# A change to a kernel

A Trainium2 kernel in raw Bass. Each change is traced through the code before it is run; then its result is given, and at the end why.

## The inputs

From the reference program:

~~~python
kernel_name = 'mk_adaln_d1_jaxref_r8_9ca452'
_drawn_inputs = setup_inputs
def setup_inputs(seed: int=0):
    np.random.seed(seed)
    _w = jnp.asarray
    def _L0_attn_setup():
        import jax, jax.numpy as jnp
        import numpy as np
        B, T, C, H = (2, 256, 128, 16)
        D_K = C // H
        key = jax.random.key(seed)
        kx, kq, kk, kv, ko = jax.random.split(key, 5)
        std_qkv = (2.0 / (C + H * D_K)) ** 0.5
        std_o = (2.0 / (H * D_K + C)) ** 0.5
        return {'x': jax.random.normal(kx, (B, T, C), dtype=jnp.float32), 'Q': jax.random.normal(kq, (C, H, D_K), dtype=jnp.float32) * std_qkv, 'K': jax.random.normal(kk, (C, H, D_K), dtype=jnp.float32) * std_qkv, 'V': jax.random.normal(kv, (C, H, D_K), dtype=jnp.float32) * std_qkv, 'O': jax.random.normal(ko, (H * D_K, C), dtype=jnp.float32) * std_o}
    _L0_attn_in = _L0_attn_setup()
    def _L0_ffn_setup():
        import jax, jax.numpy as jnp
        import numpy as np
        E = 8
        K = 2
        CAP_FACTOR = 1.0
        key = jax.random.key(seed)
        ks = jax.random.split(key, 5)
        B, T, C, H = (4, 256, 128, 512)
        x = jax.random.normal(ks[0], (B, T, C), dtype=jnp.float32)
        Wr = jax.random.normal(ks[1], (C, E), dtype=jnp.float32) * 0.02
        br = jnp.zeros((E,), jnp.float32)
        W1 = jax.random.normal(ks[2], (E, C, H), dtype=jnp.float32) * 0.02
        b1 = jnp.zeros((E, H), jnp.float32)
        W2 = jax.random.normal(ks[3], (E, H, C), dtype=jnp.float32) * 0.02
        b2 = jnp.zeros((E, C), jnp.float32)
        return {'x': x, 'Wr': Wr, 'br': br, 'W1': W1, 'b1': b1, 'W2': W2, 'b2': b2}
    _L0_ffn_in = _L0_ffn_setup()
    _L0_c = _w((lambda *s: np.random.randn(*s).astype(np.float32) * 0.05)(8, 128))
    _L0_wmod = _w((lambda *s: np.random.randn(*s).astype(np.float32) * 0.05)(128, 6 * 128) * 128 ** (-0.5))
    _d = {'L0_attn_x': _L0_attn_in['x'], 'L0_attn_Q': _L0_attn_in['Q'], 'L0_attn_K': _L0_attn_in['K'], 'L0_attn_V': _L0_attn_in['V'], 'L0_attn_O': _L0_attn_in['O'], 'L0_ffn_Wr': _L0_ffn_in['Wr'], 'L0_ffn_br': _L0_ffn_in['br'], 'L0_ffn_W1': _L0_ffn_in['W1'], 'L0_ffn_b1': _L0_ffn_in['b1'], 'L0_ffn_W2': _L0_ffn_in['W2'], 'L0_ffn_b2': _L0_ffn_in['b2'], 'L0_c': _L0_c, 'L0_wmod': _L0_wmod}
    _x0 = _d['L0_attn_x']
    _d['L0_attn_x'] = jax.random.normal(jax.random.fold_in(jax.random.key(seed), 1), (8, 512, 128), dtype=_x0.dtype)
    del _x0
    return _d
def setup_inputs(seed=0):
    import zlib
    import numpy as np
    out = dict(_drawn_inputs(seed))
    spreads = {'L0_ffn_br': (0.0, 0.498), 'L0_ffn_b1': (0.0, 0.8), 'L0_ffn_b2': (0.0, 0.588)}
    factors = {'L0_ffn_Wr': 4.224, 'L0_ffn_W1': 7.452, 'L0_ffn_W2': 6.787}
    for name, (base, spread) in spreads.items():
        noise = np.random.default_rng([zlib.crc32(name.encode()), seed]).standard_normal(out[name].shape)
        drawn = base * np.exp(spread * noise) if base else spread * noise
        out[name] = jnp.asarray(drawn.astype(out[name].dtype))
    for name, factor in factors.items():
        out[name] = (out[name] * factor).astype(out[name].dtype)
    return out
~~~

## The kernel

This version passes the check below. Parts that the changes do not touch are left out, as marked.

~~~python
from contextlib import ExitStack
import concourse.bass as bass
from concourse import mybir
F32 = mybir.dt.float32
BF16 = mybir.dt.bfloat16
U32 = mybir.dt.uint32
ALU = mybir.AluOpType
ACT = mybir.ActivationFunctionType
AX = mybir.AxisListType
P = 128
B, T, C, H = 8, 512, 128, 16
D = C // H
NT = T // P
N = B * T
E = 8
FF = 512
NF = FF // P
CAP = N * 2 // E
ROW = 2 * C + 2
MOD, H2, GATE, DEST = slice(0, C), slice(C, 2 * C), 2 * C, 2 * C + 1
FAR = 1.0e6
NEG = -3.0e38
EPS = 1e-5
SCALE = float(D) ** 0.5
HALVES = 2
HH = H // HALVES
ORDER = [0, 2, 4, 6, 1, 3, 5, 7]
PARTS = 3
QROWS = PARTS * D
SROWS = PARTS * QROWS
MROW = SROWS
LROWS = SROWS + PARTS
LOADS = 16 * 2 * PARTS
KPARTS = 2 * PARTS - 1
UNITS = ([(0, p, 1) for p in range(8)] + [(1, p, 1) for p in range(8)]
         + [(2, p, 2) for p in range(0, 8, 2)] + [(3, p, 4) for p in range(0, 8, 4)])
UH = len(UNITS)
UB = HALVES * UH
GROUPS = [range(0, 4), range(4, 8), range(8, 12), range(12, 16), range(16, 20), range(20, 22)]
GB = HALVES * len(GROUPS)
SRING = 3
TRING = 3
PRING = UH // 2
FILLS = 16
ZEROS = 8
FILL_AT = [UB + 42 + 6 * i for i in range(FILLS)] + [UB + 142 + 13 * i for i in range(ZEROS)]
def width(kind):
    return T - P * kind
def group_of(u):
    return [n for n, g in enumerate(GROUPS) if u in g][0]
def ring(s, n):
    return s % n if s < UB - UB % n else s - (UB - UB % n)
def ring_before(s, n):
    for back in range(1, UB):
        if ring((s - back) % UB, n) == ring(s, n):
            return (1, s - back + UB) if s < back else (0, s - back)
SCORE, SHIFT = UB, 88
OUT = SHIFT + UB
ROUTE = OUT + UB
LAST = ROUTE + 56
def due(n, g):
    b, s = divmod(n - g, UB)
    return b if s == 0 and 0 <= b < B else None
def unit(n, g):
    b, s = divmod(n - g, UB)
    return (b, s) if 0 <= b < B else (None, None)
PV_AT = [SHIFT + g for g in (8, 12, 13, 23, 23, 25, 27, 34, 34, 44, 45, 46)]
AT = {
# ... lines 69 to 79 left out
R_LOG = 42
R_TOP1, R_LOG2, R_TOP2, R_GAP = (42, 42, 43, 43, 44), 45, (47, 47, 48, 48, 49), 50
R_SEL, R_SWAP, R_IDS, R_DEN, R_ONE, R_TWO, R_RANK = 51, 50, 54, 53, 54, 63, 54
SCATTER_AT = [ROUTE + g for g in (17, 21, 34, 34, 37, 47, 48, 52)]
M_USES = {
# ... lines 85 to 89 left out
EARLY = 29
CLEAR, ROWS_OUT, MODULATE, REST = 47, 84, 26, 50
AHEAD = ("stat1", "mean1", "dev1", "norm1", "h1_T", "h1", "q", "q1", "qr", "q2", "q3", "k", "k1", "kr", "k2", "k3",
         "qstore", "kstore", "load0")
FIRST = {"v": 28, "v_copy": 28, "load1": AT["load0"] + 1}
def place(name, b):
    if b == 0 and name in FIRST:
        return FIRST[name]
    return AT[name] + UB * b - (EARLY if b == 1 and name in AHEAD else 0)
def at(n, name):
    for b in range(B):
        if place(name, b) == n:
            return b
    return None
def m_before(name, b):
    order = list(M_USES)
    mine = (place(name, b), order.index(name))
    uses = [((place(u, v), order.index(u)), M_USES[u][0], M_USES[u][1] * v + M_USES[u][2])
            for u in order for v in range(B)]
    uses = [use for use in uses if use[0] < mine]
    return max(uses)[1:] if uses else None
def adaln_moe_kernel(nc, x, wq, wk, wv, wo, wr, br, w1, b1, w2, b2, cT, wmod, out):
    ctx = ExitStack()
    with ctx:
        def sb(name, shape, dt=F32):
            return ctx.enter_context(nc.sbuf_tensor(name, shape, dt))
        def sem(name):
            return ctx.enter_context(nc.semaphore(name))
        modd = nc.dram_tensor("mod_dram", [B, 4 * C], F32).ap()
        qd = nc.dram_tensor("q_dram", [2, PARTS, P, T], BF16).ap()
        kd = nc.dram_tensor("k_dram", [2, KPARTS, P, T], BF16).ap()
        slots = nc.dram_tensor("slots_dram", [E * CAP, ROW], F32).ap()
        picks = nc.dram_tensor("picks_dram", [2 * N, C], F32).ap()
        xall = sb("xall", [P, B, NT, C])
# ... lines 124 to 156 left out
        tokid = sb("tokid", [P, 2, NT])
# ... lines 158 to 182 left out
        on = sb("on", [P, NT, C])
# ... lines 184 to 186 left out
        rows = sb("rows", [P, 2, 2, NT, ROW])
# ... lines 188 to 205 left out
        over = sb("over", [P, 2, NT])
# ... lines 207 to 212 left out
        yout = qf[:, 5632:5632 + 2 * T].rearrange("p (a j c) -> p a j c", a=2, j=NT)
        two = kf.rearrange("p (b k j c) -> p b k j c", b=B, k=2, j=NT)
        slotin = prob[:, :, :].rearrange("p a t -> p (a t)")[:, 0:4 * NT * ROW]\
            .rearrange("p (a j c) -> p a j c", a=4, j=NT)
        dest = sb("dest", [P, 4, NT], U32)
        ps = ctx.enter_context(nc.psum_tensor("ps", [P, 8, T], F32))
        SB_, TB, OB, M = 0, SRING, SRING + TRING, SRING + TRING + 1
        mb = ps[:, M, :].bitcast(BF16)
        names = """maskrow_set x0_in x1_in x_in wqkv_in wo_in mod_w_in route_w_in b_in prefilled zeroed mod_stored modB_in
        c_exp c_set modT_mm modrow_mm mod_T mod_row mod_sgn mod_abs mod_max mod_out
        consts ident0 consts_b carry0 ones_set ones_in vpad_set
        s1_bn s1_var s1_v s1_rstd s1_norm s1_tr h1_ready
        q_mm k_mm v_mm v_copied q1 q2 q3 qr k1 k2 k3 kr v_placed
        q_stored k_stored half0_loaded0 half0_loaded1 half1_loaded0 half1_loaded1
        scored maxed n1 nr n2 n3 m_tr m_copied mrow0_in mrow1_in
        shifted expd masked pved o_copied o_tr o_rec o_norm oT_tr oT_copied proj_mm wo_ga x1_done
        s2_bn s2_var s2_v s2_rstd s2_norm h2_a h2_b rows_b h2T_tr h2T_copied logit_mm
        r_log r_top1 r_eq1 r_pick1 r_best1 r_swap r_hot1 r_log2 r_top2 r_eq2 r_pick2 r_best2 r_hot2 r_sel
        g_gap g_exp g_den g_one g_two id_set rank_mm r_rank r_carry r_prod r_myrank r_myslot
        r_over r_index scattered0 scattered1 sent_most id_next table_in
        w_in0 w_in1 slot_in0 slot_in1 slot_in2 slot_in3 slot_tr slot_T hid_mm hid_done y_mm y_add y_done dest_done
        picked0 picked1 gb_in0 gb_in1 x2_low x2 out_done""".split()
        S = {n: sem(n) for n in names}
        two_in = [sem(f"two_in{b}") for b in range(B)]
        low_in = [sem(f"low_in{b}") for b in range(0, B, 4)]
        block = ctx.enter_context(nc.Block())
        def earlier(b, back=1):
            return b >= back
        def down_bank(n, j):
            return (5, 6, 7, 4)[j] if n == 2 * E - 1 else 4 + n % 2
        @block.sync
        def _(sp):
            sp.dma_start(xall[:, 0], x[0].rearrange("(j p) c -> p j c", p=P)).then_inc(S["x0_in"], 16)
            sp.dma_start(wq_sb[:, :], wq).then_inc(S["wqkv_in"], 16)
            sp.dma_start(wk_sb[:, :], wk).then_inc(S["wqkv_in"], 16)
            sp.dma_start(wv_sb[:, :], wv).then_inc(S["wqkv_in"], 16)
            sp.dma_start(xall[:, 1], x[1].rearrange("(j p) c -> p j c", p=P)).then_inc(S["x1_in"], 16)
            sp.wait_ge(S["ones_set"], 1)
            for z in range(2):
                sp.dma_start(krows[MROW:LROWS, z].rearrange("p h (n m) -> p (h n) m", m=P),
                             onesb[0:PARTS, None, :].to_broadcast([PARTS, H * NT, P])).then_inc(S["ones_in"], 16)
            def load_rest():
                sp.dma_start(xall[:, 2:B], x[2:B].rearrange("b (j p) c -> p b j c", p=P)).then_inc(S["x_in"], 16)
                sp.dma_start(wo_sb[:, :], wo).then_inc(S["wo_in"], 16)
                sp.dma_start(wr_sb[:, :], wr).then_inc(S["route_w_in"], 16)
                sp.dma_start(br_sb[:, :], br.partition_broadcast(P)).then_inc(S["route_w_in"], 16)
                sp.dma_start(b1_sb[:, :], b1).then_inc(S["b_in"], 16)
                sp.dma_start(b2_sb[:, :, :], b2.partition_broadcast(P)).then_inc(S["b_in"], 16)
            def store_modulation():
                sp.wait_ge(S["mod_out"], 3)
                sp.dma_start(modd, mrow).then_inc(S["mod_stored"], 16)
            def load_modulation():
                sp.wait_ge(S["mod_stored"], 16)
                sp.dma_start(modB[:, :, :], modd.partition_broadcast(P)).then_inc(S["modB_in"], 16)
            def store_queries(b):
                if earlier(b, 2):
                    for half in range(HALVES):
                        sp.wait_ge(S[f"half{half}_loaded{b % 2}"], LOADS * (b // 2))
                for a in range(PARTS):
                    sp.wait_ge(S[f"q{a + 1}"], b + 1)
                    sp.dma_start(qd[b % 2, a], qpart[:, a]).then_inc(S["q_stored"], 16)
            def store_keys(b):
                if earlier(b, 2):
                    for half in range(HALVES):
                        sp.wait_ge(S[f"half{half}_loaded{b % 2}"], LOADS * (b // 2))
                for a in range(PARTS):
                    sp.wait_ge(S[f"k{a + 1}"], b + 1)
                    for i in range(a, KPARTS, PARTS):
                        sp.dma_start(kd[b % 2, i], kpart[:, a]).then_inc(S["k_stored"], 16)
# ... lines 282 to 294 left out
            def load_maxima(b, half):
                par, heads = b % 2, slice(half * HH, (half + 1) * HH)
                sp.wait_ge(S["m_copied"], 2 * b + half + 1)
                for i in range(PARTS):
                    sp.dma_start(qrows[MROW + i:MROW + i + 1, par, heads],
                                 mT[i * HH:(i + 1) * HH, half]).then_inc(S[f"mrow{half}_in"], 16)
            def load_gb(b):
                if earlier(b, 2):
                    sp.wait_ge(S[f"scattered{b % 2}"], 16 * 2 * NT * (b // 2))
                else:
                    sp.wait_ge(S["modB_in"], 16)
                sp.dma_start(rows[:, b % 2, :, :, MOD].rearrange("p k j c -> p (k j) c"),
                             modB[:, b, None, 3 * C:4 * C].to_broadcast([P, 2 * NT, C]))\
                  .then_inc(S[f"gb_in{b % 2}"], 16)
            def copy_row(b):
                sp.wait_ge(S["h2_b"], b + 1)
                if earlier(b, 2):
                    sp.wait_ge(S[f"scattered{b % 2}"], 16 * 2 * NT * (b // 2))
                sp.dma_start(rows[:, b % 2, 1, :, H2], rows[:, b % 2, 0, :, H2]).then_inc(S["rows_b"], 16)
# ... lines 314 to 350 left out
            def load_slots(n):
                if n >= 4:
                    sp.wait_ge(S["y_done"], NT * (n - 3))
                    sp.wait_ge(S["dest_done"], n - 3)
                sp.dma_start(slotin[:, n % 4], slots[n * T:(n + 1) * T, :].rearrange("(j p) c -> p j c", p=P))\
                  .then_inc(S[f"slot_in{n % 4}"], 16)
            def load_expert(e):
                if e >= 2:
                    sp.wait_ge(S["y_mm"], 2 * e - 2)
                sp.dma_start(w1_sb[:, e % 2], w1[e]).then_inc(S[f"w_in{e % 2}"], 16)
                sp.dma_start(w2_sb[:, e % 2], w2[e].rearrange("(k p) c -> p k c", p=P)).then_inc(S[f"w_in{e % 2}"], 16)
            sp.wait_ge(S["o_copied"], 2 * B)
            load_expert(0)
            load_expert(1)
            for par in range(2):
                sp.wait_ge(S[f"scattered{par}"], 16 * 2 * NT * (B // 2))
            for n in range(2 * E):
                load_slots(n)
                if n >= 4 and n % 2 == 0:
                    load_expert(n // 2)
            pv = picks.rearrange("(k b p j) c -> b k p j c", k=2, b=B, p=P)
            for k, e in ((0, E - 1), (1, E)):
                for par in range(2):
                    sp.wait_ge(S[f"picked{par}"], 16 * NT * e)
                for b in range(B):
                    sp.dma_start(two[:, b, k], pv[b, k]).then_inc(two_in[b] if k else low_in[b // 4], 16)
            for b in range(B):
                sp.wait_ge(S["x2"], b + 1)
                sp.dma_start(out[b].rearrange("(j p) c -> p j c", p=P), xall[:, b]).then_inc(S["out_done"], 16)
            sp.wait_ge(S["out_done"], 16 * B)
        @block.tensor
        def _(pe):
            mm = nc.tensor.matmul
            def idle_products(n, bank):
                for _ in range(n):
                    mm(ps[:, bank, :], onesb[:, :], onesb[:, None, :].to_broadcast([P, T // P, P]), start=True, stop=True)
            pe.wait_ge(S["ones_set"], 1)
            idle_products(10, SB_)
            pe.wait_ge(S["mod_w_in"], 32)
            pe.wait_ge(S["c_set"], 3)
            for j, z in enumerate((0, 1, 3, 4)):
                last = mm(ps[:, M, j * B:(j + 1) * B], wmod_sb[:, z * C:(z + 1) * C], csilu[:, :],
                          start=True, stop=True)
            last.then_inc(S["modT_mm"], 1)
            idle_products(7, SB_)
            pe.wait_ge(S["mod_T"], 4)
            pe.wait_ge(S["consts"], 7)
            pe.wait_ge(S["wqkv_in"], 48)
            def modulation_rows():
                mm(ps[0:B, OB, :], csilu[:, :], wmod_sb[:, 2 * C:6 * C], start=True, stop=True)\
                    .then_inc(S["modrow_mm"], 1)
            def m_free(name, b):
                use = m_before(name, b)
                if use:
                    pe.wait_ge(S[use[0]], use[1])
            def h1_T(b):
                pe.wait_ge(S["s1_norm"], NT * (b + 1))
                m_free("h1_T", b)
                for j in range(NT):
                    last = nc.tensor.transpose(ps[:, M, j * P:(j + 1) * P], l1[:, j, :], ident[:, :])
                last.then_inc(S["s1_tr"], 1)
            def queries(b):
                pe.wait_ge(S["h1_ready"], b + 1)
                m_free("q", b)
                mm(ps[:, M, :], wq_sb[:, :], h1T[:, :], start=True, stop=True).then_inc(S["q_mm"], 1)
            def keys(b):
                m_free("k", b)
                mm(ps[:, M, :], wk_sb[:, :], h1T[:, :], start=True, stop=True).then_inc(S["k_mm"], 1)
            def value_rows(b):
                m_free("v", b)
                for j in range(NT):
                    last = mm(ps[:, M, j * P:(j + 1) * P], h1T[:, j * P:(j + 1) * P], wv_sb[:, :],
                              start=True, stop=True)
                last.then_inc(S["v_mm"], 1)
            def maxima_T(b, half):
                pe.wait_ge(S["n3"], 2 * b + half + 1)
                m_free(f"m{half}", b)
                for j in range(NT):
                    last = nc.tensor.transpose(mb[0:PARTS * HH, j * P:(j + 1) * P],
                                               mparts[:, half, j].rearrange("p a h -> p (a h)"), identb[:, :])
                last.then_inc(S["m_tr"], 1)
# ... lines 432 to 487 left out
            def sums_T(b, half):
                pe.wait_ge(S["o_copied"], 2 * b + half + 1)
                m_free(f"o{half}_T", b)
                for j in range(NT):
                    last = nc.tensor.transpose(ps[:, M, j * P:(j + 1) * P], oS[:, half, j * P:(j + 1) * P],
                                               ident[:, :])
                last.then_inc(S["o_tr"], 1)
            def heads_T(b):
                pe.wait_ge(S["o_norm"], 4 * b + 4)
                m_free("o_T", b)
                for j in range(NT):
                    last = nc.tensor.transpose(ps[:, M, j * P:(j + 1) * P], on[:, j, :], ident[:, :])
                last.then_inc(S["oT_tr"], 1)
            def project(b):
                pe.wait_ge(S["wo_ga"], b + 1)
                pe.wait_ge(S["oT_copied"], b + 1)
                m_free("proj", b)
                for j in range(NT):
                    last = mm(ps[:, M, j * P:(j + 1) * P], oT[:, j * P:(j + 1) * P], wo_ga[:, :],
                              start=True, stop=True)
                last.then_inc(S["proj_mm"], 1)
            def h2_T(b):
                pe.wait_ge(S["s2_norm"], NT * (b + 1))
                m_free("h2_T", b)
                for j in range(NT):
                    last = nc.tensor.transpose(ps[:, M, j * P:(j + 1) * P], l2[:, j, :], ident[:, :])
                last.then_inc(S["h2T_tr"], 1)
            def logits(b):
                if not earlier(b):
                    pe.wait_ge(S["route_w_in"], 32)
                pe.wait_ge(S["h2T_copied"], b + 1)
                m_free("logit", b)
                for j in range(NT):
                    last = mm(ps[:, M, j * E:(j + 1) * E], h2T[:, j * P:(j + 1) * P], wr_sb[:, :],
                              start=True, stop=True)
                last.then_inc(S["logit_mm"], 1)
            def ranks(b):
                pe.wait_ge(S["r_sel"], b + 1)
                m_free("rank", b)
                for j in range(NT + 1):
                    reg = ps[:, M, j * E:(j + 1) * E]
                    for k in range(j):
                        last = mm(reg, onesb[:, :], sel[:, k, :], start=(k == 0), stop=(j == NT and k == j - 1))
                    if j < NT:
                        last = mm(reg, upper[:, :], sel[:, j, :], start=(j == 0), stop=True)
                last.then_inc(S["rank_mm"], 1)
# ... lines 534 to 593 left out
            def up(n):
                if n % 2 == 0:
                    pe.wait_ge(S[f"w_in{n // 2 % 2}"], 32 * (n // 4 + 1))
                pe.wait_ge(S["slot_T"], n + 1)
                for k in range(NF):
                    if n:
                        pe.wait_ge(S["hid_done"], NF * (n - 1) + k + 1)
                    mm(ps[:, k, :], w1_sb[:, n // 2 % 2, k * P:(k + 1) * P], slotT[:, n % 2, :],
                       start=True, stop=True).then_inc(S["hid_mm"], 1)
            def slots_T(n):
                pe.wait_ge(S[f"slot_in{n % 4}"], 16 * (n // 4 + 1))
                if n:
                    pe.wait_ge(S["slot_T"], n)
                for j in range(NT):
                    last = nc.tensor.transpose(ps[:, 6, j * P:(j + 1) * P], slotin[:, n % 4, j, H2], ident[:, :])
                last.then_inc(S["slot_tr"], 1)
            def down(n):
                pe.wait_ge(S["hid_done"], NF * (n + 1))
                if n >= 2:
                    pe.wait_ge(S["y_add"], n - 1)
                for j in range(NT):
                    for k in range(NF):
                        last = mm(ps[:, down_bank(n, j), j * P:(j + 1) * P], hid[:, n % 2, k, j * P:(j + 1) * P],
                                  w2_sb[:, n // 2 % 2, k, :], start=(k == 0), stop=(k == NF - 1))
                    if n == 2 * E - 1 or j == NT - 1:
                        last.then_inc(S["y_mm"], 1)
# ... lines 620 to 642 left out
        def _(act):
# ... lines 644 to 648 left out
            def h1_copy(b):
                if not earlier(b):
                    act.wait_ge(S["mod_T"], 4)
                act.wait_ge(S["s1_tr"], b + 1)
                fn(h1T[:, :], ps[:, M, :], ACT.Identity, bias=saT[:, b:b + 1],
                   scale=caT[:, b:b + 1]).then_inc(S["h1_ready"], 1)
            def first_part(b, z, part):
                act.wait_ge(S[z + "_mm"], b + 1)
                if earlier(b):
                    act.wait_ge(S[z + "_stored"], 16 * (PARTS if z == "q" else KPARTS) * b)
                fn(part[:, 0, :], ps[:, M, :], ACT.Copy).then_inc(S[z + "1"], 1)
            def second_part(b, z, z32, part):
                act.wait_ge(S[z + "r"], b + 1)
                if earlier(b):
                    act.wait_ge(S[z + "_stored"], 16 * (PARTS if z == "q" else KPARTS) * b)
                fn(part[:, 1, :], z32[:, :], ACT.Copy).then_inc(S[z + "2"], 1)
            def copy_values(b):
                act.wait_ge(S["v_mm"], b + 1)
                if earlier(b):
                    act.wait_ge(S["v_placed"], b)
                fn(vtmp[:, :, :], ps[:, M, :].rearrange("p (j c) -> p j c", j=NT), ACT.Copy)\
                    .then_inc(S["v_copied"], 1)
            def modulation_copy():
                act.wait_ge(S["modrow_mm"], 1)
                fn(mrow, ps[0:B, OB, :], ACT.Copy).then_inc(S["mod_row"], 1)
            def copy_maxima(b, half):
                act.wait_ge(S["m_tr"], 2 * b + half + 1)
                if earlier(b):
                    act.wait_ge(S[f"mrow{half}_in"], 48 * b)
                fn(mT[:, half, :], mb[0:PARTS * HH, 0:T], ACT.Copy).then_inc(S["m_copied"], 1)
# ... lines 679 to 691 left out
            def copy_sums(b, half):
                act.wait_ge(S["pved"], GB * b + len(GROUPS) * (half + 1))
                if earlier(b):
                    act.wait_ge(S["o_tr"], 2 * b + half - 1)
                fn(oS[:, half, :], ps[:, OB, :], ACT.Copy).then_inc(S["o_copied"], 1)
            def copy_heads(b):
                act.wait_ge(S["oT_tr"], b + 1)
                if earlier(b):
                    act.wait_ge(S["proj_mm"], b)
                fn(oT[:, :], ps[:, M, :], ACT.Copy).then_inc(S["oT_copied"], 1)
            def h2_copy(b):
                act.wait_ge(S["h2T_tr"], b + 1)
                if earlier(b):
                    act.wait_ge(S["logit_mm"], b)
                fn(h2T[:, :], ps[:, M, :], ACT.Identity, bias=sbT[:, b:b + 1],
                   scale=cbT[:, b:b + 1]).then_inc(S["h2T_copied"], 1)
            def gate_exp(b):
                act.wait_ge(S["g_gap"], b + 1)
                if earlier(b):
                    act.wait_ge(S["g_two"], b)
                fn(gexp[:, :], gap[:, :], ACT.Exp).then_inc(S["g_exp"], 1)
# ... lines 713 to 776 left out
            def gelu(n, q, e):
                if not earlier(n):
                    act.wait_ge(S["b_in"], 32)
                if earlier(n, 2):
                    act.wait_ge(S["y_mm"], n - 1)
                for k in range(NF):
                    act.wait_ge(S["hid_mm"], NF * n + k + 1)
                    fn(hid[:, q % 2, k, :], ps[:, k, :], ACT.Gelu,
                       bias=b1_sb[:, bass.ds(NF * e + k, 1)]).then_inc(S["hid_done"], 1)
# ... lines 786 to 788 left out
        def _(dve):
            tt, ts, red = nc.vector.tensor_tensor, nc.vector.tensor_scalar, nc.vector.tensor_reduce
            stt, cp = nc.vector.scalar_tensor_tensor, nc.vector.tensor_copy
            def modulation_columns():
                dve.wait_ge(S["c_exp"], 1)
                ts(csig[:, :], csig[:, :], 1.0, None, ALU.add).then_inc(S["c_set"], 1)
                dve.wait_ge(S["c_set"], 1)
                nc.vector.reciprocal(csig[:, :], csig[:, :]).then_inc(S["c_set"], 1)
                dve.wait_ge(S["c_set"], 2)
                dve.wait_ge(S["mod_w_in"], 32)
                tt(csilu[:, :], csig[:, :], cT_sb[:, :], ALU.mult).then_inc(S["c_set"], 1)
                dve.wait_ge(S["modT_mm"], 1)
                cp(saT[:, :], ps[:, M, 0:B]).then_inc(S["mod_T"], 1)
                ts(caT[:, :], ps[:, M, B:2 * B], 1.0, None, ALU.add).then_inc(S["mod_T"], 1)
                cp(sbT[:, :], ps[:, M, 2 * B:3 * B]).then_inc(S["mod_T"], 1)
                ts(cbT[:, :], ps[:, M, 3 * B:4 * B], 1.0, None, ALU.add).then_inc(S["mod_T"], 1)
                nc.vector.memset(carry[:, :], 0.0).then_inc(S["carry0"], 1)
                dve.wait_ge(S["carry0"], 1)
                dve.wait_ge(S["consts_b"], 1)
            def modulation_rows():
# ... lines 809 to 813 left out
                for n, (a, z) in enumerate(((0, C), (3 * C, 4 * C))):
                    tt(mrow[:, a:z], mrow[:, a:z], msgn[:, a:z], ALU.mult).then_inc(S["mod_abs"], 1)
                    dve.wait_ge(S["mod_abs"], n + 1)
                    ts(mrow[:, a:z], mrow[:, a:z], 0.25, None, ALU.max).then_inc(S["mod_max"], 1)
                    dve.wait_ge(S["mod_max"], n + 1)
                    tt(mrow[:, a:z], mrow[:, a:z], msgn[:, a:z], ALU.mult).then_inc(S["mod_out"], 1)
                ts(mrow[:, 2 * C:3 * C], mrow[:, 2 * C:3 * C], 1.0, None, ALU.add).then_inc(S["mod_out"], 1)
            def statistics(x_, z, stat):
                for j in range(NT):
                    last = nc.vector.bn_stats(stat[:, j, :], x_[:, j, :])
                last.then_inc(S[f"s{z}_bn"], 1)
            def first_statistics(b):
                if b < 3:
                    dve.wait_ge(S[("x0_in", "x1_in", "x_in")[b]], 16)
                if earlier(b):
                    dve.wait_ge(S["s1_var"], b)
                statistics(xall[:, b], 1, l1b)
            def mean_and_variance(b, z, stat, mv):
                dve.wait_ge(S[f"s{z}_bn"], b + 1)
                if earlier(b):
                    dve.wait_ge(S[f"s{z}_norm"], NT * b)
                    dve.wait_ge(S[f"s{z}_v"], b)
                for j in range(NT):
                    last = nc.vector.bn_aggr(mv[:, j, :], stat[:, j, :])
                last.then_inc(S[f"s{z}_var"], 1)
            def normalised(b, z, l_, x_, mv, rstd):
                dve.wait_ge(S[f"s{z}_rstd"], b + 1)
                if earlier(b):
                    dve.wait_ge(S["s1_tr" if z == 1 else "h2T_tr"], b)
                    if z == 2:
                        dve.wait_ge(S["h2_a"], b)
                for j in range(NT):
                    ts(l_[:, j, :], x_[:, j, :], mv[:, j, 0:1], rstd[:, j:j + 1], ALU.subtract, ALU.mult)\
                        .then_inc(S[f"s{z}_norm"], 1)
            def rest(b, z, z32, part):
                dve.wait_ge(S[z + "1"], b + 1)
                if earlier(b):
                    dve.wait_ge(S[z + "3"], b)
                tt(z32[:, :], ps[:, M, :], part[:, 0, :], ALU.subtract).then_inc(S[z + "r"], 1)
            def maximum(b, s):
                half, (kind, pos, nh) = s // UH, UNITS[s % UH]
# ... lines 855 to 858 left out
                if nh == 1:
                    if not earlier(b) and s == 0:
                        dve.wait_ge(S["maskrow_set"], 2)
                    nc.vector.tensor_tensor_reduce(
                        ps[:, SB_ + ring(s, SRING), 0:w], ps[:, SB_ + ring(s, SRING), 0:w], maskrow[:, T - w:T], -1.0, -NEG,
                        ALU.add, ALU.min, negmax[:, half, NT - 1 - kind, pos:pos + 1]).then_inc(S["maxed"], 1)
                    return
                red(negmax[:, half, NT - 1 - kind, pos:pos + nh],
                    ps[:, SB_ + ring(s, SRING), 0:nh * w].rearrange("p (n w) -> p n w", n=nh),
                    AX.X, ALU.max, negate=True).then_inc(S["maxed"], 1)
            def split_maxima(b, half, n):
                z = 2 * b + half
                def part(i):
                    return mparts[:, half, :, i, :]
# ... lines 873 to 877 left out
                if n == 1:
                    dve.wait_ge(S["n1"], z + 1)
                    tt(negrest[:, half], negmax[:, half], part(0), ALU.subtract).then_inc(S["nr"], 1)
                if n == 2:
                    dve.wait_ge(S["nr"], z + 1)
                    cp(part(1), negrest[:, half]).then_inc(S["n2"], 1)
                if n == 3:
                    dve.wait_ge(S["n2"], z + 1)
                    tt(part(2), negrest[:, half], part(1), ALU.subtract).then_inc(S["n3"], 1)
            def normalise(b, half, n):
                z = 2 * b + half
# ... lines 889 to 904 left out
            def add_projection(b):
                dve.wait_ge(S["proj_mm"], b + 1)
                tt(xall[:, b], ps[:, M, :].rearrange("p (j c) -> p j c", j=NT), xall[:, b], ALU.add)\
                    .then_inc(S["x1_done"], 1)
            def second_statistics(b):
                dve.wait_ge(S["x1_done"], b + 1)
                if earlier(b):
                    dve.wait_ge(S["s2_var"], b)
                statistics(xall[:, b], 2, l2b)
            def over_experts(v):
                return v.unsqueeze(2).to_broadcast([P, NT, E])
            def over_tiles(v):
                return v.unsqueeze(1).to_broadcast([P, NT, E])
            def route(b, s):
                u = b % 2
                if s == R_LOG:
# ... lines 921 to 923 left out
                    tt(lg[:, :, :], ps[:, M, 0:NT * E].rearrange("p (j e) -> p j e", j=NT),
                       over_tiles(br_sb[:, :]), ALU.add).then_inc(S["r_log"], 1)
                for k, (s0, src) in enumerate(((R_TOP1, lg), (R_TOP2, lg2))):
                    z = str(k + 1)
# ... lines 928 to 937 left out
                    if s == s0[2]:
                        dve.wait_ge(S["r_eq" + z], b + 1)
                        tt(pick[:, :, :], eq[:, :, :], over_tiles(erev[:, :]), ALU.mult).then_inc(S["r_pick" + z], 1)
                    if s == s0[3]:
                        dve.wait_ge(S["r_pick" + z], b + 1)
# ... lines 943 to 952 left out
                if s == R_LOG2:
                    dve.wait_ge(S["r_hot1"], b + 1)
                    stt(lg2[:, :, :], hot[:, 0], NEG, lg[:, :, :], ALU.mult, ALU.add).then_inc(S["r_log2"], 1)
                if s == R_GAP:
                    dve.wait_ge(S["r_top2"], b + 1)
                    if earlier(b):
                        dve.wait_ge(S["g_exp"], b)
                    tt(gap[:, :], top[:, 1, :], top[:, 0, :], ALU.subtract).then_inc(S["g_gap"], 1)
                if s == R_SEL:
                    dve.wait_ge(S["r_hot2"], b + 1)
                    if earlier(b):
                        dve.wait_ge(S["rank_mm"], b)
                    tt(sel[:, :, :], hot[:, 0], hot[:, 1], ALU.add).then_inc(S["r_sel"], 1)
                if s == R_SWAP:
                    dve.wait_ge(S["r_best2"], b + 1)
                    if earlier(b):
                        dve.wait_ge(S["id_set"], 2 * b)
                    tt(swap[:, :], best[:, 1, :], best[:, 0, :], ALU.is_gt).then_inc(S["r_swap"], 1)
                if s == R_IDS:
                    dve.wait_ge(S["r_swap"], b + 1)
# ... lines 973 to 975 left out
                    for k in range(2):
                        stt(rows[:, u, k, :, DEST], swap[:, :], float(N - 2 * N * k), tokid[:, k, :],
                            ALU.mult, ALU.add).then_inc(S["id_set"], 1)
                if s == R_DEN:
                    dve.wait_ge(S["g_exp"], b + 1)
                    ts(gden[:, :], gexp[:, :], 1.0, None, ALU.add).then_inc(S["g_den"], 1)
                if s == R_ONE:
                    dve.wait_ge(S["g_den"], b + 1)
# ... lines 984 to 986 left out
                if s == R_TWO:
                    dve.wait_ge(S["g_one"], b + 1)
                    tt(rows[:, u, 1, :, GATE], gexp[:, :], rows[:, u, 0, :, GATE], ALU.mult).then_inc(S["g_two"], 1)
                if s == R_RANK:
                    dve.wait_ge(S["rank_mm"], b + 1)
# ... lines 992 to 994 left out
                    tt(rank[:, :, :], ps[:, M, 0:NT * E].rearrange("p (j e) -> p j e", j=NT),
                       over_tiles(carry[:, :]), ALU.add).then_inc(S["r_rank"], 1)
                    dve.wait_ge(S["r_rank"], b + 1)
                    tt(carry[:, :], ps[:, M, NT * E:(NT + 1) * E], carry[:, :], ALU.add)\
# ... lines 999 to 1006 left out
                if s == R_RANK + 2:
                    dve.wait_ge(S["r_prod"], b + 1)
                    if earlier(b):
                        dve.wait_ge(S["r_over"], b)
                        dve.wait_ge(S["r_myslot"], b)
                    red(myrank[:, :, :], prod[:, :, :, :], AX.X, ALU.add).then_inc(S["r_myrank"], 1)
                if s == R_RANK + 3:
                    dve.wait_ge(S["r_myrank"], b + 1)
# ... lines 1015 to 1081 left out
            def slots_copy(n):
                dve.wait_ge(S["slot_tr"], n + 1)
                if n >= 2:
                    dve.wait_ge(S["hid_mm"], NF * (n - 1))
                cp(slotT[:, n % 2, :], ps[:, 6, :]).then_inc(S["slot_T"], 1)
                if n >= 4:
                    dve.wait_ge(S[f"picked{n % 2}"], 16 * NT * (n // 2 - 1))
                cp(dest[:, n % 4, :], slotin[:, n % 4, :, DEST]).then_inc(S["dest_done"], 1)
            def add_bias(n):
                dve.wait_ge(S["y_mm"], n + 1)
                if n:
                    dve.wait_ge(S["y_done"], NT * n)
                tt(ysum, ps[:, 4 + n % 2, :].rearrange("p (j c) -> p j c", j=NT),
                   b2_sb[:, n // 2:n // 2 + 1, :].to_broadcast([P, NT, C]), ALU.add).then_inc(S["y_add"], 1)
                dve.wait_ge(S["y_add"], n + 1)
            def add_bias_of(n, j):
                dve.wait_ge(S["y_mm"], n + j + 1)
                if j == 0:
                    dve.wait_ge(S["y_done"], NT * n)
                tt(ysum[:, j], ps[:, down_bank(n, j), j * P:(j + 1) * P], b2_sb[:, n // 2], ALU.add)\
                    .then_inc(S["y_add"], 1)
                dve.wait_ge(S["y_add"], n + j + 1)
            def gated(n, j):
                stt(yout[:, n % 2, j], ysum[:, j], slotin[:, n % 4, j, GATE:GATE + 1], slotin[:, n % 4, j, MOD],
                    ALU.mult, ALU.mult).then_inc(S["y_done"], 1)
            def finish(n):
                if n == 2 * E - 1:
                    dve.wait_ge(S[f"picked{n % 2}"], 16 * NT * (n // 2))
                    for j in range(NT):
                        add_bias_of(n, j)
                        gated(n, j)
                    return
                add_bias(n)
                if n >= 2:
                    dve.wait_ge(S[f"picked{n % 2}"], 16 * NT * (n // 2))
                for j in range(NT):
                    gated(n, j)
            def add(b, k):
                if k:
                    dve.wait_ge(two_in[b], 16)
                    dve.wait_ge(S["x2_low"], b + 1)
                elif b % 4 == 0:
                    dve.wait_ge(low_in[b // 4], 16 * 4)
                tt(xall[:, b], xall[:, b], two[:, b, k], ALU.add).then_inc(S["x2" if k else "x2_low"], 1)
            dve.wait_ge(S["b_in"], 32)
            slots_copy(0)
            slots_copy(1)
            for n in range(2 * E):
                if n + 2 < 2 * E:
                    slots_copy(n + 2)
                finish(n)
            for k in range(2):
                for b in range(B):
                    add(b, k)
        @block.gpsimd
        def _(pool):
            sel_, tt, ts = nc.gpsimd.affine_select, nc.gpsimd.tensor_tensor, nc.gpsimd.tensor_scalar
            ms = nc.gpsimd.memset
            ms(ident[:, :], 0.0).then_inc(S["ident0"], 1)
            ms(identb[:, :], 0.0).then_inc(S["ident0"], 1)
            ms(mask[:, :, :], 0.0).then_inc(S["ident0"], 1)
            ms(upper[:, :], 1.0).then_inc(S["ident0"], 1)
            ms(empty[:, :], 0.0).then_inc(S["ident0"], 1)
            ms(onesb[:, :], 1.0).then_inc(S["ones_set"], 1)
            ms(vhalf[:, :], -0.5).then_inc(S["consts"], 1)
            ms(zeros[:, :], 0.0).then_inc(S["consts"], 1)
            pool.wait_ge(S["ident0"], 5)
            ms(empty[:, DEST:DEST + 1], FAR).then_inc(S["consts"], 1)
            sel_(out=ident[:, :], in_=ident[:, :], compare_op=ALU.not_equal, fill=1.0, base=0,
                 pattern=[[-1, P]], channel_multiplier=1).then_inc(S["consts"], 1)
            sel_(out=identb[:, :], in_=identb[:, :], compare_op=ALU.not_equal, fill=1.0, base=0,
                 pattern=[[-1, P]], channel_multiplier=1).then_inc(S["consts"], 1)
            ms(maskrow[:, :], 0.0).then_inc(S["maskrow_set"], 1)
            pool.wait_ge(S["maskrow_set"], 1)
            sel_(out=maskrow[:, T - P:T], in_=maskrow[:, T - P:T], compare_op=ALU.is_ge, fill=NEG, base=0,
                 pattern=[[-1, P]], channel_multiplier=1).then_inc(S["maskrow_set"], 1)
            sel_(out=mask[:, :, :], in_=mask[:, :, :], compare_op=ALU.is_ge, fill=NEG, base=0,
                 pattern=[[0, 4], [-1, P]], channel_multiplier=1).then_inc(S["consts"], 1)
            sel_(out=upper[:, :], in_=upper[:, :], compare_op=ALU.is_gt, fill=0.0, base=0,
                 pattern=[[1, P]], channel_multiplier=-1).then_inc(S["consts"], 1)
            nc.gpsimd.iota(erev[:, :], [[-1, E]], base=E, channel_multiplier=0,
                           allow_small_or_imprecise_dtypes=True).then_inc(S["consts_b"], 1)
            nc.gpsimd.iota(tokid[:, :, :], [[N, 2], [1, NT]], base=0, channel_multiplier=NT,
                           allow_small_or_imprecise_dtypes=True).then_inc(S["id_next"], 1)
            def clear_values():
                ms(vpad[:, :, :, :, :], 0.0).then_inc(S["vpad_set"], 1)
                pool.wait_ge(S["vpad_set"], 1)
                vslot = vpad[:, :, :, :, :].rearrange("p a j (x i) c -> p (a j x) i c", i=2)
                for i in range(2):
                    ms(vslot[:, :, i, (D + 1) * i + D], 1.0).then_inc(S["vpad_set"], 1)
            def deviation(b, z, mv, v, rstd):
                pool.wait_ge(S[f"s{z}_var"], b + 1)
                ts(v[:, :], mv[:, :, 1], EPS, None, ALU.add).then_inc(S[f"s{z}_v"], 1)
                pool.wait_ge(S[f"s{z}_v"], b + 1)
                if earlier(b):
                    pool.wait_ge(S[f"s{z}_norm"], NT * b)
                tt(rstd[:, :], v[:, :], vhalf[:, :], ALU.pow).then_inc(S[f"s{z}_rstd"], 1)
            def third_part(b, z, z32, part):
                pool.wait_ge(S[z + "2"], b + 1)
                if earlier(b):
                    pool.wait_ge(S[z + "_stored"], 16 * (PARTS if z == "q" else KPARTS) * b)
                tt(part[:, 2, :], z32[:, :], part[:, 1, :], ALU.subtract).then_inc(S[z + "3"], 1)
            def gate_projection(b):
                if earlier(b):
                    pool.wait_ge(S["proj_mm"], b)
                else:
                    pool.wait_ge(S["wo_in"], 16)
                    pool.wait_ge(S["modB_in"], 16)
                tt(wo_ga[:, :], wo_sb[:, :], modB[:, b, 0:C], ALU.mult).then_inc(S["wo_ga"], 1)
            def place_values(b):
                par = b % 2
                if not earlier(b):
                    pool.wait_ge(S["vpad_set"], 3)
                pool.wait_ge(S["v_copied"], b + 1)
                if earlier(b, 2):
                    pool.wait_ge(S["pved"], GB * (b - 1))
                dst = vpad[:, par].rearrange("p j (x i) c -> p (j x) i c", i=2)
                src = vtmp[:, :, :].rearrange("p j (x i d) -> p (j x) i d", i=2, d=D)
                for i in range(2):
                    last = nc.gpsimd.tensor_copy(dst[:, :, i, (D + 1) * i:(D + 1) * i + D], src[:, :, i, :])
                last.then_inc(S["v_placed"], 1)
            def causal(b, s):
                kind, pos, nh = UNITS[s % UH]
                w = width(kind)
                pool.wait_ge(S["expd"], UB * b + s + 1)
                blk = prob[:, s % PRING, 0:nh * w].rearrange("p (n w) -> p n w", n=nh)[:, :, 0:P]
                sel_(out=blk, in_=blk, compare_op=ALU.is_ge, fill=0.0, base=0,
                     pattern=[[0, nh], [1, P]], channel_multiplier=-1).then_inc(S["masked"], 1)
            def h2_scale(b):
                pool.wait_ge(S["s2_norm"], NT * (b + 1))
                if earlier(b):
                    pool.wait_ge(S["h2_b"], b)
                tt(h2[:, :, :], l2[:, :, :], modB[:, b:b + 1, 2 * C:3 * C].to_broadcast([P, NT, C]),
                   ALU.mult).then_inc(S["h2_a"], 1)
            def h2_add(b):
                pool.wait_ge(S["h2_a"], b + 1)
                if earlier(b, 2):
                    pool.wait_ge(S[f"scattered{b % 2}"], 16 * 2 * NT * (b // 2))
                    pool.wait_ge(S["rows_b"], 16 * (b - 1))
                tt(rows[:, b % 2, 0, :, H2], h2[:, :, :],
                   modB[:, b:b + 1, C:2 * C].to_broadcast([P, NT, C]), ALU.add).then_inc(S["h2_b"], 1)
            def next_ids(b):
                pool.wait_ge(S["id_set"], 2 * (b + 1))
                ts(tokid[:, :, :], tokid[:, :, :], float(T), None, ALU.add).then_inc(S["id_next"], 1)
            def scatter(b, n):
                u, (k, j) = b % 2, divmod(n, NT)
# ... lines 1228 to 1273 left out
                    causal(b, s)
                for z, g in enumerate(SCATTER_AT):
                    b = due(n, g)
                    if b is not None:
                        scatter(b, z)
            for n in range(UB * (B - 1) + LAST):
                step(n)
            def send(n):
                if not earlier(n):
                    pool.wait_ge(S["zeroed"], 16 * ZEROS)
                pool.wait_ge(S["dest_done"], n + 1)
                for j in range(NT):
                    pool.wait_ge(S["y_done"], NT * n + j + 1)
                    pool.indirect_dma_start(picks, bass.IndirectOffsetOnAxis(dest[:, n % 4, j:j + 1], 0),
                                            yout[:, n % 2, j, :], None, bounds_check=2 * N - 1,
                                            oob_is_err=False).then_inc(S[f"picked{n % 2}"], 16)
            for n in range(2 * E):
                send(n)
def kernel(L0_attn_x, L0_attn_Q, L0_attn_K, L0_attn_V, L0_attn_O, L0_ffn_Wr, L0_ffn_br, L0_ffn_W1,
           L0_ffn_b1, L0_ffn_W2, L0_ffn_b2, L0_c, L0_wmod):
    import numpy as np
    import concourse.bacc as bacc
    from concourse.bass_utils import run_bass_kernel_spmd
    heads = [half * HH + h for half in range(HALVES) for h in ORDER]
    def by_position(w):
        return np.asarray(w)[:, heads, :].transpose(0, 2, 1).reshape(C, C)
    arrays = {
        "x": L0_attn_x,
        "wq": by_position(L0_attn_Q),
        "wk": by_position(L0_attn_K),
        "wv": np.asarray(L0_attn_V).reshape(C, C),
        "wo": L0_attn_O,
        "wr": L0_ffn_Wr,
        "br": L0_ffn_br,
        "w1": L0_ffn_W1,
        "b1": np.asarray(L0_ffn_b1).reshape(E * NF, P).transpose(1, 0),
        "w2": L0_ffn_W2,
        "b2": L0_ffn_b2,
        "cT": np.asarray(L0_c).transpose(1, 0),
        "wmod": L0_wmod,
    }
    arrays = {"in_" + n: np.ascontiguousarray(a) for n, a in arrays.items()}
    nc = bacc.Bacc("TRN2", target_bir_lowering=False, num_devices=1)
    aps = [nc.dram_tensor(n, a.shape, mybir.dt.from_np(a.dtype), kind="ExternalInput").ap()
           for n, a in arrays.items()]
    out = nc.dram_tensor("out_0", (B, T, C), F32, kind="ExternalOutput").ap()
    adaln_moe_kernel(nc, *aps, out)
    r = run_bass_kernel_spmd(nc, [arrays], core_ids=[0])
    return r.results[0]["out_0"]
~~~

## The check

Each version is built for the chip and then run in the instruction-level simulator with its race detector on. The run must end, and the outputs must be finite and agree with the reference within bounds. A version can fail by a data race, a semaphore race, a deadlock, NaN or inf, wrong values, a read of memory that it has not written, or a refusal by the build. The simulator fills memory that was never written with NaN and refuses most reads of bytes that still belong to an earlier tile. The race detector takes semaphore waits and drains, with what follows from them, as order. Queue order serves between TensorE's matmuls and transposes, except in the row-tile case below; on another engine it does not order a compute instruction's write after an earlier compute instruction's read, whatever the distance. It also counts as data races, when nothing orders them, two engines on one PSUM bank and 32-partition quadrant, reads included; two matmuls from different row tiles of one tiling mode into one bank and quadrant; and two Pool instructions in which different Q7 cores both read or both write the same 16 partitions, the cores being counted from each operand's start partition. A wait on an engine's compute instruction covers its earlier compute instructions. Most reads of SBUF or PSUM bytes last written under another tensor's name are refused, padding included.

## Change 1, to the kernel above

~~~diff
--- before.py
+++ after.py
@@ -43,6 +43,7 @@
 PRING = UH // 2
 FILLS = 16
 ZEROS = 8
+SUMS = 4
 FILL_AT = [UB + 42 + 6 * i for i in range(FILLS)] + [UB + 142 + 13 * i for i in range(ZEROS)]
 def width(kind):
     return T - P * kind
@@ -231,9 +232,8 @@
         g_gap g_exp g_den g_one g_two id_set rank_mm r_rank r_carry r_prod r_myrank r_myslot
         r_over r_index scattered0 scattered1 sent_most id_next table_in
         w_in0 w_in1 slot_in0 slot_in1 slot_in2 slot_in3 slot_tr slot_T hid_mm hid_done y_mm y_add y_done dest_done
-        picked0 picked1 gb_in0 gb_in1 x2_low x2 out_done""".split()
+        picked0 picked1 gb_in0 gb_in1 x2_low out_done summed""".split()
         S = {n: sem(n) for n in names}
-        two_in = [sem(f"two_in{b}") for b in range(B)]
         low_in = [sem(f"low_in{b}") for b in range(0, B, 4)]
         block = ctx.enter_context(nc.Block())
         def earlier(b, back=1):
@@ -368,16 +368,15 @@
                 load_slots(n)
                 if n >= 4 and n % 2 == 0:
                     load_expert(n // 2)
-            pv = picks.rearrange("(k b p j) c -> b k p j c", k=2, b=B, p=P)
-            for k, e in ((0, E - 1), (1, E)):
-                for par in range(2):
-                    sp.wait_ge(S[f"picked{par}"], 16 * NT * e)
-                for b in range(B):
-                    sp.dma_start(two[:, b, k], pv[b, k]).then_inc(two_in[b] if k else low_in[b // 4], 16)
+            low = picks.rearrange("(k b j p) c -> k b p j c", k=2, b=B, p=P)[0]
+            for par in range(2):
+                sp.wait_ge(S[f"picked{par}"], 16 * NT * (E - 1))
             for b in range(B):
-                sp.wait_ge(S["x2"], b + 1)
+                sp.dma_start(two[:, b, 0], low[b]).then_inc(low_in[b // 4], 16)
+            for b in range(B):
+                sp.wait_ge(S["x2_low"], b + 1)
                 sp.dma_start(out[b].rearrange("(j p) c -> p j c", p=P), xall[:, b]).then_inc(S["out_done"], 16)
-            sp.wait_ge(S["out_done"], 16 * B)
+            sp.wait_ge(S["summed"], 16 * SUMS)
         @block.tensor
         def _(pe):
             mm = nc.tensor.matmul
@@ -1116,13 +1115,10 @@
                     dve.wait_ge(S[f"picked{n % 2}"], 16 * NT * (n // 2))
                 for j in range(NT):
                     gated(n, j)
-            def add(b, k):
-                if k:
-                    dve.wait_ge(two_in[b], 16)
-                    dve.wait_ge(S["x2_low"], b + 1)
-                elif b % 4 == 0:
+            def add_low(b):
+                if b % 4 == 0:
                     dve.wait_ge(low_in[b // 4], 16 * 4)
-                tt(xall[:, b], xall[:, b], two[:, b, k], ALU.add).then_inc(S["x2" if k else "x2_low"], 1)
+                tt(xall[:, b], xall[:, b], two[:, b, 0], ALU.add).then_inc(S["x2_low"], 1)
             dve.wait_ge(S["b_in"], 32)
             slots_copy(0)
             slots_copy(1)
@@ -1130,9 +1126,8 @@
                 if n + 2 < 2 * E:
                     slots_copy(n + 2)
                 finish(n)
-            for k in range(2):
-                for b in range(B):
-                    add(b, k)
+            for b in range(B):
+                add_low(b)
         @block.gpsimd
         def _(pool):
             sel_, tt, ts = nc.gpsimd.affine_select, nc.gpsimd.tensor_tensor, nc.gpsimd.tensor_scalar
@@ -1161,7 +1156,7 @@
                  pattern=[[1, P]], channel_multiplier=-1).then_inc(S["consts"], 1)
             nc.gpsimd.iota(erev[:, :], [[-1, E]], base=E, channel_multiplier=0,
                            allow_small_or_imprecise_dtypes=True).then_inc(S["consts_b"], 1)
-            nc.gpsimd.iota(tokid[:, :, :], [[N, 2], [1, NT]], base=0, channel_multiplier=NT,
+            nc.gpsimd.iota(tokid[:, :, :], [[N, 2], [P, NT]], base=0, channel_multiplier=1,
                            allow_small_or_imprecise_dtypes=True).then_inc(S["id_next"], 1)
             def clear_values():
                 ms(vpad[:, :, :, :, :], 0.0).then_inc(S["vpad_set"], 1)
@@ -1289,6 +1284,13 @@
                                             oob_is_err=False).then_inc(S[f"picked{n % 2}"], 16)
             for n in range(2 * E):
                 send(n)
+            pool.wait_ge(S["out_done"], 16 * B)
+            for par in range(2):
+                pool.wait_ge(S[f"picked{par}"], 16 * NT * E)
+            total = out.rearrange("b t c -> (b t) c").rearrange("(z n m) c -> z n (m c)", z=SUMS, m=NT)
+            high = picks[N:2 * N, :].rearrange("(z n m) c -> z n (m c)", z=SUMS, m=NT)
+            for z in range(SUMS):
+                pool.dma_start(total[z], high[z], accum_op=ALU.add, max_dma_last_dim=8192).then_inc(S["summed"], 16)
 def kernel(L0_attn_x, L0_attn_Q, L0_attn_K, L0_attn_V, L0_attn_O, L0_ffn_Wr, L0_ffn_br, L0_ffn_W1,
            L0_ffn_b1, L0_ffn_W2, L0_ffn_b2, L0_c, L0_wmod):
     import numpy as np
~~~

### Trace

1. The diff, hunk by hunk.
 - `SUMS = 4` is a new constant.
 - Semaphores: `x2` and the list `two_in[b]` go, `summed` comes.
 - SP tail: only the low half of `picks` is loaded into `two[:, b, 0]`, now viewed `(k b j p)`. Each `out[b]` store waits on `x2_low`; the final wait is `summed >= 64`.
 - VectorE: `add(b, k)` becomes `add_low(b)`, eight adds into `xall[:, b]`.
 - GpSimd iota: `tokid` pattern goes from `[1, NT]`, multiplier `NT`, to `[P, NT]`, multiplier 1.
 - GpSimd tail: waits on `out_done` and `picked0/1`, then four accumulating DMAs `total[z] += high[z]`.

2. Removed names. `x2` was used in the SP store wait and in `add`; both are rewritten. `two_in` was used in the SP load and in `add`; both are rewritten. None of the printed code in the other phases uses either name. `low_in` still has two entries, for b=0 and b=4.

3. Token numbering. Old: token id at partition p, column j was 4p+j, plus T per batch, with the k=1 plane offset by N. The old load used row order `(k b p j)`, so it read row b*512+4p+j. New: id = 128j+p + 512b, plane 1 plus 4096. Token t in `x[b]` sits at p, j with t = 128j+p by `"(j p) c -> p j c"`. So the new id is the true token row b*512+t. The new view `(k b j p)` gives row k*4096 + b*512 + 128j + p at `low[b][p, j]`. For b=0, p=5, j=2: id 261, read row 261, xall row 261. For b=7, p=127, j=3: 3584+384+127=4095, the last low row. Both sides match.

4. Does another reader of `tokid` depend on the old order? `R_IDS` writes `rows[..., DEST] = swap*(N-2Nk) + tokid[k]`. With k=0 and swap=1 the id moves to the high plane; with k=1, 4096 is subtracted. That needs only the plane offset N, unchanged. `next_ids` adds T=512 to both planes, also unchanged. Ranks use `upper` and `sel`, not ids. The largest id is 8191, exact in fp32.

5. Is the iota legal, with the maximum in range? The pattern has two dimensions as before, with step 128 instead of 1; values reach 4096+384+127=4607, written as fp32 with the imprecise flag already set. Each (p, j) gets a distinct id, since p<128.

6. High plane addresses. `high = picks[4096:8192]` has 4096 rows; `(z n m)` with z=4, m=4 gives n=256 and shape [4, 256, 512]. `total` flattens `out` to (b t) rows, 4096, in the same grouping. Row r of high is picks[4096+r], holding token r's choice with the larger expert index, in true order; `total` row r is token r. This is why step 3's renumbering was needed, and it agrees. The rearrange `z n (m c)` merges contiguous m and c, with m stride 128 and c stride 1. `(b t)` merges with b stride 65536 = 512*128. Both merges are legal.

7. Is every high row written before it is read? Each token has two choices, and ids cover both planes when every selected token fits its slot. `CAP` is 1024, and `over` handles the excess through the left-out scatter lines; `prefill` and the `zeroed` fills cover rows with no writer. `send` waits `zeroed >= 16*ZEROS` before the first scatter to `picks`, so zeros precede them. ZEROS=8 fills over 8192 rows are in left-out `prefill`; the previous version read all 8192 rows into `two`, and the new reads cover the same rows: low by SP, high by GpSimd. The set of addresses read is therefore the same, and coverage does not change.

8. Low plane timing. SP waits `picked0/1 >= 16*4*7 = 448`, meaning n up to 13 have been sent, while n=14 and 15 (the last expert, e=7) are still open. Can expert 7 write a low row? `swap = best1 > best0`, and `best` is taken from `pick = eq*erev`, where `erev = E - e`, so a larger `best` is a smaller expert index. When the second choice has the smaller index, swap=1 sends the first choice high and the second low. So the low plane holds the smaller expert index, which is never 7 as the two choices differ. The high plane holds the larger, possibly 7. Empty slots carry `FAR`, dropped by `bounds_check`. So the early low read sees final data. As for overlap by address, expert 7's indirect writes have data-dependent rows, and the old order with k=0 waited on the same E-1 count before the same load; the new load covers the same rows with the same wait. Only the order within a load changed.

9. High plane timing. GpSimd waits `picked{par} >= 16*4*8 = 512` for both parities. Each n adds 4 DMAs of 16, and each parity has 8 n, giving 512: the full count. The DMA skill page says only the full increment means landed, and here it is full.

10. Store against accumulate. `out_done >= 16*8 = 128` is the full total of eight stores. All of `out` has landed before the first accumulating DMA. The Trainium skill's DMA page warns that an accumulate beside another access to the same bytes loses writes; the stores are complete, and the four `z` ranges are disjoint (1024 rows each), so no two accumulates share a row. Within one DMA each destination element is named once.

11. Can the waits lock? The GpSimd tail follows every `send`, and needs SP stores. SP stores need `x2_low`, from VectorE after `finish(15)`. VectorE's `finish(15)` needs `picked1 >= 448` and `y_mm`, neither behind the new tail. SP's last wait needs `summed`, from GpSimd. SP's low load needs `picked` 448 from earlier sends. There is no cycle. `y_done` for n=15 comes from `gated`, before `add_low`.

12. VectorE adds. `add_low(0)` waits `low_in[0] >= 64`, which is four loads of 16, and b=4 waits `low_in[1] >= 64`. Each wait takes the full total of its semaphore. `xall[:, b]` was last written by `add_projection`, covered by `x1_done` waits; the same tensor and engine were used before. The chained second add, which needed `x2_low`, is gone. The store of `xall[:, b]` waits `x2_low >= b+1`, and adds signal in order.

13. `two` is an alias of `kf`: `[:, b, 0]` is still shaped [P, NT, C], and `low[b]` is [p, j, c]. Each 512-byte row is a contiguous run, and a run per (p, j) is 128*4 descriptors. Old runs were 2 KiB per partition; the count is small against 65,535 per engine. The bytes beneath `kf` were loaded into in the old version at the same point.

14. Is the new DMA legal? It is issued from GpSimd, where the skill places accumulation (SWDGE only). Both sides are DRAM, fp32, with no cast. Rows are 512 elements, or 2 KiB, within CCE's 2048-element maximum; `max_dma_last_dim=8192` is not below 512 elements or 2048 bytes. 256 rows per DMA gives 16 rows per engine. Descriptor ring use is 256 pairs per DMA, 1024 in all; the earlier 128-row scatters make 128 each. The Trainium skill does not give a ring count that this exceeds. The operand order `(out, in)` matches other calls.

15. Semaphore order. `summed` receives 16 from four DMAs and is waited at 64, its total, so partial fills cannot pass it. `out_done` now has its waiter on GpSimd only, at full total. `picked` waits on GpSimd follow its own increments, at the total.

16. Accuracy. The result is (x + low) + high, in the same order of addition as before, with fp32 accumulate in the DMA.

17. Weighing. Renumbering, views and dest ids agree; planes are separated by expert index; the new waits on `summed`, on `out_done` and, in the GpSimd tail, on `picked` are at full totals. The riskiest new access is the read-modify-write of `out`, closed by `pool.wait_ge(S["out_done"], 16 * B)` with the `picked` waits at 512. Remaining doubt lies in the builder's handling of DRAM-to-DRAM accumulation and the left-out lines of `scatter` and `route`. The forecast is a pass.

Verdict before the run: it passes the check (chance of passing: 84 in 100).

### Result

The version passed the check. It also gave the right result on a Trainium2 chip.

## Why change 1 passed

A near version was refused by the build:

~~~text
AssertionError: dma_start(accum_op=add): each DMA descriptor would accumulate 8192 source elements, over the DGE compute engine's limit of 2048 (NEURON_ISA_TPB_DMA_MAX_CCE_ELEMENT); on TRN2 such a descriptor aborts, hangs or returns wrong sums. Pass max_dma_last_dim=8192 (bytes) or smaller to split the rows.
  line 1322, in kernel: adaln_moe_kernel(nc, *aps, out)
  line 1131, in adaln_moe_kernel: @block.gpsimd
  line 1293, in _: pool.dma_start(total[z], high[z], accum_op=ALU.add).then_inc(S["summed"], 16)
~~~

From that version to this one:

~~~diff
--- before.py
+++ after.py
@@ -1291,5 +1291,5 @@
             high = picks[N:2 * N, :].rearrange("(z n m) c -> z n (m c)", z=SUMS, m=NT)
             for z in range(SUMS):
-                pool.dma_start(total[z], high[z], accum_op=ALU.add).then_inc(S["summed"], 16)
+                pool.dma_start(total[z], high[z], accum_op=ALU.add, max_dma_last_dim=8192).then_inc(S["summed"], 16)
 def kernel(L0_attn_x, L0_attn_Q, L0_attn_K, L0_attn_V, L0_attn_O, L0_ffn_Wr, L0_ffn_br, L0_ffn_W1,
            L0_ffn_b1, L0_ffn_W2, L0_ffn_b2, L0_c, L0_wmod):
~~~

The place most likely to break is the accumulating DMA in the GpSimd tail. `total[z]` and `high[z]` are written as 256 rows of 512 elements, but those rows lie end to end: 131072 contiguous elements. The near version, without `max_dma_last_dim=8192`, was refused because each descriptor "would accumulate 8192 source elements", over the limit of 2048. 131072 / 16 = 8192, so the builder likely joins the rows and cuts the run into 16; the message gives only the count. The added argument is in bytes: 8192 / 4 = 2048 fp32 elements, exactly the limit. The rule comes from the message; the DMA page of the Trainium skill also gives 2048 for trn2. The message adds that on the chip such a descriptor aborts, hangs or returns wrong sums.

The order holds through `pool.wait_ge(S["out_done"], 16 * B)`, all eight stores, and the `picked` waits at 512, all sends. The four `z` ranges share no row. The new `tokid` pattern gives true token rows, so row r of `high` belongs to row r of `total`, and the SP view `(k b j p)` reads the low half in the same order. What omitting those waits would do is not run.

The trace in hindsight. Steps 9 and 10 close the ordering risk, and steps 3 and 6 the row match. Step 14 reached the right verdict on the descriptor limit by a wrong count. "Rows are 512 elements, or 2 KiB, within CCE's 2048-element maximum" is false of the descriptors: the message counts 8192 elements each without the cap, and 2048 each is the most the cap allows. So "256 pairs per DMA, 1024 in all" is likely 131072 / 2048 = 64 and 256 (not run). "16 rows per engine" holds as a share of the data: 16 * 512 = 8192 elements, which under the cap is likely four descriptors of 2048 (not run). The step also took `max_dma_last_dim=8192` for a cap that does not bind on 512-element rows, while the near version shows that the build refuses the DMA without it.

Steps 7 and 8 rested partly on left-out `prefill`, `scatter` and `route`. The result settles step 17's doubt over DRAM-to-DRAM accumulation, on the chip too.

To carry over. When a DMA between DRAM tensors gains `accum_op`, count the elements per descriptor after contiguous rows are joined, not per written row, and check that `max_dma_last_dim` in bytes keeps them at 2048 or fewer. Then check that the waits before it cover every store to its destination and every write to its source at the full semaphore total.
